# A change to a kernel

A Trainium2 kernel in raw Bass. Each change is traced through the code before it is run; then its result is given, and at the end why.

## The reference

~~~python
import numpy as np
import jax
import jax.numpy as jnp
def _softmax(x, axis=-1):
    return jax.nn.softmax(x, axis=axis)
def _gelu(x):
    return jax.nn.gelu(x, approximate=True)
def _silu(x):
    return jax.nn.silu(x)
def _sigmoid(x):
    return jax.nn.sigmoid(x)
def _layernorm(x, axis=-1, eps=1e-05):
    m = jnp.mean(x, axis=axis, keepdims=True)
    v = jnp.var(x, axis=axis, keepdims=True)
    return (x - m) / jnp.sqrt(v + eps)
def _scatter_add(tgt, idx, src, axis=0):
    return tgt.at[idx].add(src)
def _segment_sum(src, seg, n):
    return jax.ops.segment_sum(src, seg, n)
kernel_name = 'mk_rec_standalone_d1_rec_r8_f1486a'
def setup_inputs(seed: int=0):
    np.random.seed(seed)
    _w = jnp.asarray
    def _rec_inputs():
        import jax
        import jax.numpy as jnp
        _rk = jax.random.key(seed)
        r_feature = -0.0002422 + 0.999987 * jax.random.normal(jax.random.fold_in(_rk, 1), (2048, 200, 64), jnp.float32)
        return r_feature
    r_feature = _rec_inputs()
    def _L0_rec_setup():
        import jax, jax.numpy as jnp
        import numpy as np
        B, F, E = (256, 200, 64)
        key = jax.random.key(seed)
        k1, k2 = jax.random.split(key)
        feature = jax.random.normal(k1, (B, F, E), dtype=jnp.float32)
        weight = 0.01 * jax.random.normal(k2, (F, E, E), dtype=jnp.float32)
        return {'feature': feature, 'weight': weight}
    _L0_rec_all = _L0_rec_setup()
    _L0_rec_in = {k: v for k, v in _L0_rec_all.items() if k in ('weight',)}
    del _L0_rec_all
    return {'r_feature': r_feature, 'L0_rec_weight': _L0_rec_in['weight']}
def reference(r_feature, L0_rec_weight):
    import jax
    import jax.numpy as jnp
    def _L0_rec_ref(feature, weight):
        import jax, jax.numpy as jnp
        import numpy as np
        B, F, E = (256, 200, 64)
        bilinear = jnp.einsum('bie,ied->bid', feature, weight)
        out = jnp.einsum('bid,bjd->bij', bilinear, feature)
        return out
    y = _L0_rec_ref(r_feature, L0_rec_weight)
    return y
_drawn_inputs = setup_inputs
def setup_inputs(seed=0):
    import zlib
    import numpy as np
    out = dict(_drawn_inputs(seed))
    spreads = {}
    factors = {}
    for name, (base, spread) in spreads.items():
        noise = np.random.default_rng([zlib.crc32(name.encode()), seed]).standard_normal(out[name].shape)
        drawn = base * np.exp(spread * noise) if base else spread * noise
        out[name] = jnp.asarray(drawn.astype(out[name].dtype))
    for name, factor in factors.items():
        out[name] = (out[name] * factor).astype(out[name].dtype)
    return out
~~~

## The kernel

This version passes the check below.

~~~python
from contextlib import ExitStack
import concourse.bass as bass
from concourse import mybir
from concourse.alu_op_type import AluOpType as ALU
F32 = mybir.dt.float32
def feature_interaction(nc, feature, weight, out):
    B, F, E = feature.shape
    NB = 128
    BLOCKS = B // NB
    FH = F // 2
    C = 4
    R = 4
    NG = FH // C
    QUADS = NB // R
    PB = 2
    SETS_B = NB // PB
    XSLOTS = 5
    TILES = 3
    OSLOTS = 16
    REST = 8
    WSLOTS = 3
    WG = 2
    FA = FH // 16 * 16
    assert 2 * E == 128 and B % NB == 0 and FH % C == 0 and NG <= QUADS and R == 2 * PB
    assert PB * F <= 512 and C * NB == 512 and OSLOTS % REST == 0 and (BLOCKS * SETS_B) % OSLOTS == 0
    feature_v = feature.rearrange("b f e -> b (f e)")
    weight_v = weight.rearrange("(m h) e d -> h e m d", h=2)
    out_v = out.rearrange("b (m h) j -> m b (h j)", h=2)
    weighed_at = {t * 7 // 6: t for t in range(NG)}
    transposed_at = {k: t + 1 for k, t in weighed_at.items() if t + 1 < NG}
    transposed_at[QUADS - 1] = NG
    assert len(weighed_at) == NG and max(weighed_at) < QUADS - 2 and all(k >= t for k, t in weighed_at.items())
    ctx = ExitStack()
    with ctx:
        def sbuf(name, shape):
            return ctx.enter_context(nc.sbuf_tensor(name, shape, F32))
        def sem(name):
            return ctx.enter_context(nc.semaphore(name))
        w = sbuf("w", [128, FH, E])
        ident = sbuf("ident", [128, 128])
        x = sbuf("x", [128, XSLOTS, 2 * C * E])
        xt = sbuf("xt", [128, QUADS, QUADS, C, R])
        bl = sbuf("bl", [128, NB, NB])
        win = sbuf("win", [128, WSLOTS, R, F + 1])
        staging = sbuf("staging", [FH, OSLOTS, PB, 2, F])
        ps = [ctx.enter_context(nc.psum_tensor(f"ps{q}", [128, 2, 512], F32)) for q in range(TILES)]
        tp = ctx.enter_context(nc.psum_tensor("tp", [128, 512], F32))
        bp = ctx.enter_context(nc.psum_tensor("bp", [128, 512], F32))
        tp_first = [tp[:], ps[0][:, 0, :], ps[0][:, 1, :]]
        bp_first = [bp[:], ps[1][:, 0, :], ps[1][:, 1, :]]
        w_loaded = [sem(f"w_loaded{i}") for i in range((NG + WG - 1) // WG)]
        x_loaded = [sem(f"x_loaded{i}") for i in range(XSLOTS)]
        ident_zero = sem("ident_zero")
        ident_ready = sem("ident_ready")
        transposed = sem("transposed")
        xt_stored = sem("xt_stored")
        bilinear_done = sem("bilinear_done")
        bl_stored = sem("bl_stored")
        own_filled = sem("own_filled")
        win_filled = sem("win_filled")
        scores_done = sem("scores_done")
        staged_act = sem("staged_act")
        staged_dve = sem("staged_dve")
        out_written = [sem(f"out_written{i}") for i in range(OSLOTS)]
        rest_written = [sem(f"rest_written{i}") for i in range(OSLOTS // REST)]
        block = ctx.enter_context(nc.Block())
        def transpose_tile(n, t):
            return tp_first[t % 3] if n == 0 else tp[:]
        def bilinear_tile(n, t):
            return bp_first[t % 3] if n == 0 else bp[:]
        def group_of_xt(n, t):
            return xt[:, t, :, :, :] if n % 2 == 0 else xt[:, :, t, :, :]
        def quad_of_xt(n, k):
            return xt[:, 0:NG, k, :, :] if n % 2 == 0 else xt[:, k, 0:NG, :, :]
        def group_of_bl(n, t):
            if n % 2 == 0:
                return bl[:, C * t:C * (t + 1), :]
            return bl[:, :, C * t:C * (t + 1)]
        def rows_of_bl(n, b):
            return bl[:, 0:FH, b] if n % 2 == 0 else bl[:, b, 0:FH]
        def wait_staged(engine, s):
            if s % 2 == 0:
                engine.wait_ge(staged_act, s // 2 + 1)
            else:
                engine.wait_ge(staged_dve, s // 2 + 1)
        @block.sync
        def _(sp):
            def load_x(at):
                n, t = at // NG, at % NG
                if at >= XSLOTS:
                    sp.wait_ge(transposed, at - XSLOTS + 1)
                sp.dma_start(x[:, at % XSLOTS, :],
                             feature_v[n * NB:(n + 1) * NB, 2 * C * E * t:2 * C * E * (t + 1)]
                             ).then_inc(x_loaded[at % XSLOTS], 16)
            def load_w(i):
                ms = slice(WG * C * i, min(WG * C * (i + 1), FH))
                for h in range(2):
                    sp.dma_start(w[64 * h:64 * h + 64, ms, :], weight_v[h, :, ms, :]).then_inc(w_loaded[i], 16)
            def store(s):
                slot = s % OSLOTS
                wait_staged(sp, s)
                sp.dma_start(out_v[0:FA, PB * s:PB * (s + 1), :], staging[0:FA, slot]
                             ).then_inc(out_written[slot], 16)
                if s % REST == REST - 1:
                    wait_staged(sp, s - 1)
                    for p in range(FA, FH):
                        sp.dma_start(out_v[p:p + 1, PB * (s + 1 - REST):PB * (s + 1), :],
                                     staging[p:p + 1, slot + 1 - REST:slot + 1].rearrange(
                                         "p s b h j -> p (s b) (h j)")
                                     ).then_inc(rest_written[slot // REST], 16)
            for t in range(NG + XSLOTS):
                if t % WG == 0 and t < NG:
                    load_w(t // WG)
                load_x(t)
            for n in range(BLOCKS):
                for k in range(QUADS):
                    store(n * SETS_B + 2 * k)
                    store(n * SETS_B + 2 * k + 1)
                    if k in transposed_at:
                        at = (n + 1) * NG + transposed_at[k] + XSLOTS - 1
                        if at < BLOCKS * NG:
                            load_x(at)
            for slot in range(OSLOTS):
                uses = (BLOCKS * SETS_B - slot + OSLOTS - 1) // OSLOTS
                sp.wait_ge(out_written[slot], 16 * uses)
                if slot % REST == REST - 1:
                    sp.wait_ge(rest_written[slot // REST], 16 * (FH - FA) * uses)
        @block.gpsimd
        def _(pool):
            nc.gpsimd.memset(ident[:], 0.0).then_inc(ident_zero, 1)
            pool.wait_ge(ident_zero, 1)
            nc.gpsimd.affine_select(out=ident[:], in_=ident[:], compare_op=ALU.not_equal, fill=1.0,
                                    base=0, pattern=[[-1, 128]], channel_multiplier=1
                                    ).then_inc(ident_ready, 1)
        @block.tensor
        def _(pe):
            def transposes(at):
                n, t = at // NG, at % NG
                pe.wait_ge(x_loaded[at % XSLOTS], 16 * (at // XSLOTS + 1))
                if n:
                    pe.wait_ge(xt_stored, at)
                elif t >= 3:
                    pe.wait_ge(xt_stored, t - 2)
                for c in range(C):
                    last = nc.tensor.transpose(transpose_tile(n, t)[:, NB * c:NB * (c + 1)],
                                               x[:, at % XSLOTS, 2 * E * c:2 * E * (c + 1)], ident[:])
                last.then_inc(transposed, 1)
            def bilinear(n, t):
                at = n * NG + t
                pe.wait_ge(xt_stored, at + 1)
                if n == 0:
                    pe.wait_ge(w_loaded[t // WG], 32)
                    if t >= 3:
                        pe.wait_ge(bl_stored, t - 2)
                else:
                    pe.wait_ge(bl_stored, at)
                features = group_of_xt(n, t)
                for c in range(C):
                    for h in range(2):
                        last = nc.tensor.matmul(bilinear_tile(n, t)[64 * h:64 * h + 64, NB * c:NB * (c + 1)],
                                                w[64 * h:64 * h + 64, C * t + c, :],
                                                features[64 * h:64 * h + 64, :, c, :],
                                                start=True, stop=True)
                last.then_inc(bilinear_done, 1)
            def scores(n, k, i):
                s = n * SETS_B + 2 * k + i
                if k == 0 and i == 0:
                    pe.wait_ge(bl_stored, (n + 1) * NG)
                if i == 0:
                    pe.wait_ge(win_filled, n * QUADS + k + 1)
                if s >= TILES:
                    wait_staged(pe, s - TILES)
                for b in range(PB):
                    for h in range(2):
                        last = nc.tensor.matmul(ps[s % TILES][0:FH, h, F * b:F * (b + 1)],
                                                rows_of_bl(n, R * k + PB * i + b)[64 * h:64 * h + 64],
                                                win[64 * h:64 * h + 64, (n * QUADS + k) % WSLOTS, PB * i + b,
                                                    1 - h:1 - h + F],
                                                start=True, stop=True)
                last.then_inc(scores_done, 1)
            pe.wait_ge(ident_ready, 1)
            transposes(0)
            transposes(1)
            for t in range(NG):
                if t + 2 < NG:
                    transposes(t + 2)
                bilinear(0, t)
            transposes(NG)
            for n in range(BLOCKS):
                for k in range(QUADS):
                    scores(n, k, 0)
                    scores(n, k, 1)
                    if k in transposed_at and (n + 1) * NG + transposed_at[k] < BLOCKS * NG:
                        transposes((n + 1) * NG + transposed_at[k])
                    if k in weighed_at and n + 1 < BLOCKS:
                        bilinear(n + 1, weighed_at[k])
        def stage(engine, copy, staged, s):
            slot = s % OSLOTS
            engine.wait_ge(scores_done, s + 1)
            used = s // OSLOTS
            if used:
                engine.wait_ge(out_written[slot], 16 * used)
                engine.wait_ge(rest_written[slot // REST], 16 * (FH - FA) * used)
            copy(staging[:, slot, :, :, :].rearrange("p b h j -> p h b j"),
                 ps[s % TILES][0:FH, :, 0:PB * F].rearrange("p h (b j) -> p h b j", j=F)
                 ).then_inc(staged, 1)
        @block.scalar
        def _(act):
            def store_xt(at):
                n, t = at // NG, at % NG
                act.wait_ge(transposed, at + 1)
                if n:
                    act.wait_ge(bilinear_done, n * NG)
                    act.wait_ge(own_filled, (n - 1) * QUADS + t + 1)
                nc.scalar.copy(group_of_xt(n, t),
                               transpose_tile(n, t).rearrange("p (c k r) -> p k c r", c=C, r=R)
                               ).then_inc(xt_stored, 1)
            def store_bl(n, t):
                act.wait_ge(bilinear_done, n * NG + t + 1)
                if n:
                    act.wait_ge(scores_done, (n - 1) * SETS_B + 2 * t + 2)
                cells = "p (c b) -> p c b" if n % 2 == 0 else "p (c b) -> p b c"
                nc.scalar.copy(group_of_bl(n, t), bilinear_tile(n, t).rearrange(cells, c=C)
                               ).then_inc(bl_stored, 1)
            store_xt(0)
            store_xt(1)
            for t in range(NG):
                if t + 2 < NG:
                    store_xt(t + 2)
                store_bl(0, t)
            store_xt(NG)
            for n in range(BLOCKS):
                for k in range(QUADS):
                    stage(act, nc.scalar.copy, staged_act, n * SETS_B + 2 * k)
                    if k in transposed_at and (n + 1) * NG + transposed_at[k] < BLOCKS * NG:
                        store_xt((n + 1) * NG + transposed_at[k])
                    if k in weighed_at and n + 1 < BLOCKS:
                        store_bl(n + 1, weighed_at[k])
        @block.vector
        def _(dve):
            def fill_own(q):
                n, k = q // QUADS, q % QUADS
                if k == 0:
                    dve.wait_ge(xt_stored, (n + 1) * NG)
                if q >= WSLOTS:
                    dve.wait_ge(scores_done, 2 * (q - WSLOTS) + 2)
                nc.vector.tensor_copy(win[:, q % WSLOTS, :, 1:F + 1:2].rearrange("p r (g c) -> p r g c", c=C),
                                      quad_of_xt(n, k).rearrange("p g c r -> p r g c")
                                      ).then_inc(own_filled, 1)
            def fill_other(q):
                dve.wait_ge(own_filled, q + 1)
                slot = q % WSLOTS
                nc.vector.tensor_copy(win[64:128, slot, :, 0:F:2], win[0:64, slot, :, 1:F + 1:2])
                nc.vector.tensor_copy(win[0:64, slot, :, 2:F + 1:2], win[64:128, slot, :, 1:F + 1:2]
                                      ).then_inc(win_filled, 1)
            LAST = BLOCKS * QUADS
            for q in range(WSLOTS - 1):
                fill_own(q)
                if q:
                    fill_other(q - 1)
            for q in range(LAST):
                if q + WSLOTS - 1 < LAST:
                    fill_own(q + WSLOTS - 1)
                if q + WSLOTS - 2 < LAST:
                    fill_other(q + WSLOTS - 2)
                stage(dve, nc.vector.tensor_copy, staged_dve, 2 * q + 1)
def kernel(r_feature, L0_rec_weight):
    import numpy as np
    import concourse.bacc as bacc
    from concourse.bass_utils import run_bass_kernel_spmd
    nc = bacc.Bacc("TRN2", target_bir_lowering=False, num_devices=1, dynamic_dma_scratch_size=256)
    feature = np.ascontiguousarray(r_feature)
    weight = np.ascontiguousarray(L0_rec_weight)
    B, F, _ = feature.shape
    feature_dram = nc.dram_tensor("feature_dram", feature.shape, F32, kind="ExternalInput").ap()
    weight_dram = nc.dram_tensor("weight_dram", weight.shape, F32, kind="ExternalInput").ap()
    out_dram = nc.dram_tensor("out_dram", (B, F, F), F32, kind="ExternalOutput").ap()
    feature_interaction(nc, feature_dram, weight_dram, out_dram)
    done = run_bass_kernel_spmd(nc, [{"feature_dram": feature, "weight_dram": weight}], core_ids=[0])
    return done.results[0]["out_dram"]
~~~

## The check

Each version is built for the chip and then run in the instruction-level simulator with its race detector on. The run must end, and the outputs must be finite and agree with the reference within bounds. A version can fail by a data race, a semaphore race, a deadlock, NaN or inf, wrong values, a read of memory that it has not written, or a refusal by the build. The simulator fills memory that was never written with NaN and refuses most reads of bytes that still belong to an earlier tile.

## Change 1, to the kernel above

~~~diff
--- before.py
+++ after.py
@@ -10,26 +10,27 @@
     FH = F // 2
     C = 4
     R = 4
-    NG = FH // C
+    LINES = FH // C
+    GROUPS = [8] * (FH // 8) + [FH % 8]
+    NG = len(GROUPS)
     QUADS = NB // R
     PB = 2
     SETS_B = NB // PB
-    XSLOTS = 5
+    XSLOTS = 4
     TILES = 3
-    OSLOTS = 16
-    REST = 8
-    WSLOTS = 3
-    WG = 2
+    OSLOTS = 12
+    WSLOTS = 4
     FA = FH // 16 * 16
-    assert 2 * E == 128 and B % NB == 0 and FH % C == 0 and NG <= QUADS and R == 2 * PB
-    assert PB * F <= 512 and C * NB == 512 and OSLOTS % REST == 0 and (BLOCKS * SETS_B) % OSLOTS == 0
+    assert 2 * E == 128 and B % NB == 0 and FH % 8 == C and R == 2 * PB
+    assert PB * F <= 512 and OSLOTS % 2 == 0
     feature_v = feature.rearrange("b f e -> b (f e)")
     weight_v = weight.rearrange("(m h) e d -> h e m d", h=2)
     out_v = out.rearrange("b (m h) j -> m b (h j)", h=2)
-    weighed_at = {t * 7 // 6: t for t in range(NG)}
-    transposed_at = {k: t + 1 for k, t in weighed_at.items() if t + 1 < NG}
-    transposed_at[QUADS - 1] = NG
-    assert len(weighed_at) == NG and max(weighed_at) < QUADS - 2 and all(k >= t for k, t in weighed_at.items())
+    transposed_at = {4 * u + 4 + 2 * (u // 6): u for u in range(1, NG)}
+    weighed_at = {s + 2: u for s, u in transposed_at.items()}
+    weighed_at[4] = 0
+    transposed_at[SETS_B - 2] = NG
+    assert all(s >= 2 * min(2 * u + 1, LINES - 1) + 1 for s, u in weighed_at.items())
     ctx = ExitStack()
     with ctx:
         def sbuf(name, shape):
@@ -38,17 +39,14 @@
             return ctx.enter_context(nc.semaphore(name))
         w = sbuf("w", [128, FH, E])
         ident = sbuf("ident", [128, 128])
-        x = sbuf("x", [128, XSLOTS, 2 * C * E])
+        x = sbuf("x", [128, XSLOTS, 16 * E])
         xt = sbuf("xt", [128, QUADS, QUADS, C, R])
         bl = sbuf("bl", [128, NB, NB])
         win = sbuf("win", [128, WSLOTS, R, F + 1])
         staging = sbuf("staging", [FH, OSLOTS, PB, 2, F])
         ps = [ctx.enter_context(nc.psum_tensor(f"ps{q}", [128, 2, 512], F32)) for q in range(TILES)]
-        tp = ctx.enter_context(nc.psum_tensor("tp", [128, 512], F32))
-        bp = ctx.enter_context(nc.psum_tensor("bp", [128, 512], F32))
-        tp_first = [tp[:], ps[0][:, 0, :], ps[0][:, 1, :]]
-        bp_first = [bp[:], ps[1][:, 0, :], ps[1][:, 1, :]]
-        w_loaded = [sem(f"w_loaded{i}") for i in range((NG + WG - 1) // WG)]
+        made = ctx.enter_context(nc.psum_tensor("made", [128, 2, 512], F32))
+        w_loaded = [sem(f"w_loaded{i}") for i in range(NG)]
         x_loaded = [sem(f"x_loaded{i}") for i in range(XSLOTS)]
         ident_zero = sem("ident_zero")
         ident_ready = sem("ident_ready")
@@ -62,20 +60,27 @@
         staged_act = sem("staged_act")
         staged_dve = sem("staged_dve")
         out_written = [sem(f"out_written{i}") for i in range(OSLOTS)]
-        rest_written = [sem(f"rest_written{i}") for i in range(OSLOTS // REST)]
+        rest_written = [sem(f"rest_written{i}") for i in range(OSLOTS // 2)]
         block = ctx.enter_context(nc.Block())
-        def transpose_tile(n, t):
-            return tp_first[t % 3] if n == 0 else tp[:]
-        def bilinear_tile(n, t):
-            return bp_first[t % 3] if n == 0 else bp[:]
-        def group_of_xt(n, t):
+        def transpose_tile(n, u):
+            tile = ps[0] if n == 0 and u % 2 else made
+            cells = tile[:].rearrange("p l (k c r) -> p l k c r", c=C, r=R)
+            return cells[:, 0:GROUPS[u] // C]
+        def bilinear_tile(n, u):
+            return ps[1 + u % 2] if n == 0 else made
+        def line_of_xt(n, t):
             return xt[:, t, :, :, :] if n % 2 == 0 else xt[:, :, t, :, :]
+        def group_of_xt(n, u):
+            lines = slice(2 * u, 2 * u + GROUPS[u] // C)
+            if n % 2 == 0:
+                return xt[:, lines].rearrange("p l k c r -> p k l (c r)")
+            return xt[:, :, lines].rearrange("p k l c r -> p k l (c r)")
         def quad_of_xt(n, k):
-            return xt[:, 0:NG, k, :, :] if n % 2 == 0 else xt[:, k, 0:NG, :, :]
-        def group_of_bl(n, t):
+            return xt[:, 0:LINES, k, :, :] if n % 2 == 0 else xt[:, k, 0:LINES, :, :]
+        def group_of_bl(n, u):
             if n % 2 == 0:
-                return bl[:, C * t:C * (t + 1), :]
-            return bl[:, :, C * t:C * (t + 1)]
+                return bl[:, 8 * u:8 * u + GROUPS[u], :]
+            return bl[:, :, 8 * u:8 * u + GROUPS[u]]
         def rows_of_bl(n, b):
             return bl[:, 0:FH, b] if n % 2 == 0 else bl[:, b, 0:FH]
         def wait_staged(engine, s):
@@ -86,45 +91,38 @@
         @block.sync
         def _(sp):
             def load_x(at):
-                n, t = at // NG, at % NG
+                n, u = at // NG, at % NG
                 if at >= XSLOTS:
                     sp.wait_ge(transposed, at - XSLOTS + 1)
-                sp.dma_start(x[:, at % XSLOTS, :],
-                             feature_v[n * NB:(n + 1) * NB, 2 * C * E * t:2 * C * E * (t + 1)]
+                size = 2 * E * GROUPS[u]
+                sp.dma_start(x[:, at % XSLOTS, 0:size],
+                             feature_v[n * NB:(n + 1) * NB, 16 * E * u:16 * E * u + size]
                              ).then_inc(x_loaded[at % XSLOTS], 16)
-            def load_w(i):
-                ms = slice(WG * C * i, min(WG * C * (i + 1), FH))
+            def load_w(u):
+                ms = slice(8 * u, 8 * u + GROUPS[u])
                 for h in range(2):
-                    sp.dma_start(w[64 * h:64 * h + 64, ms, :], weight_v[h, :, ms, :]).then_inc(w_loaded[i], 16)
+                    sp.dma_start(w[64 * h:64 * h + 64, ms, :], weight_v[h, :, ms, :]).then_inc(w_loaded[u], 16)
             def store(s):
                 slot = s % OSLOTS
                 wait_staged(sp, s)
                 sp.dma_start(out_v[0:FA, PB * s:PB * (s + 1), :], staging[0:FA, slot]
                              ).then_inc(out_written[slot], 16)
-                if s % REST == REST - 1:
-                    wait_staged(sp, s - 1)
-                    for p in range(FA, FH):
-                        sp.dma_start(out_v[p:p + 1, PB * (s + 1 - REST):PB * (s + 1), :],
-                                     staging[p:p + 1, slot + 1 - REST:slot + 1].rearrange(
-                                         "p s b h j -> p (s b) (h j)")
-                                     ).then_inc(rest_written[slot // REST], 16)
-            for t in range(NG + XSLOTS):
-                if t % WG == 0 and t < NG:
-                    load_w(t // WG)
-                load_x(t)
+            for u in range(NG + 1 + XSLOTS):
+                if u < NG:
+                    load_w(u)
+                load_x(u)
             for n in range(BLOCKS):
-                for k in range(QUADS):
-                    store(n * SETS_B + 2 * k)
-                    store(n * SETS_B + 2 * k + 1)
-                    if k in transposed_at:
-                        at = (n + 1) * NG + transposed_at[k] + XSLOTS - 1
+                for s in range(SETS_B):
+                    store(n * SETS_B + s)
+                    if s in transposed_at:
+                        at = (n + 1) * NG + transposed_at[s] + XSLOTS
                         if at < BLOCKS * NG:
                             load_x(at)
             for slot in range(OSLOTS):
                 uses = (BLOCKS * SETS_B - slot + OSLOTS - 1) // OSLOTS
                 sp.wait_ge(out_written[slot], 16 * uses)
-                if slot % REST == REST - 1:
-                    sp.wait_ge(rest_written[slot // REST], 16 * (FH - FA) * uses)
+                if slot % 2:
+                    sp.wait_ge(rest_written[slot // 2], 16 * uses)
         @block.gpsimd
         def _(pool):
             nc.gpsimd.memset(ident[:], 0.0).then_inc(ident_zero, 1)
@@ -132,34 +130,44 @@
             nc.gpsimd.affine_select(out=ident[:], in_=ident[:], compare_op=ALU.not_equal, fill=1.0,
                                     base=0, pattern=[[-1, 128]], channel_multiplier=1
                                     ).then_inc(ident_ready, 1)
+            def store_rest(s):
+                slot = s % OSLOTS
+                wait_staged(pool, s - 1)
+                wait_staged(pool, s)
+                nc.gpsimd.dma_start(out_v[FA:FH, PB * (s - 1):PB * (s + 1), :],
+                                    staging[FA:FH, slot - 1:slot + 1].rearrange("p s b h j -> p (s b) (h j)")
+                                    ).then_inc(rest_written[slot // 2], 16)
+            for s in range(1, BLOCKS * SETS_B, 2):
+                store_rest(s)
         @block.tensor
         def _(pe):
             def transposes(at):
-                n, t = at // NG, at % NG
+                n, u = at // NG, at % NG
                 pe.wait_ge(x_loaded[at % XSLOTS], 16 * (at // XSLOTS + 1))
                 if n:
                     pe.wait_ge(xt_stored, at)
-                elif t >= 3:
-                    pe.wait_ge(xt_stored, t - 2)
-                for c in range(C):
-                    last = nc.tensor.transpose(transpose_tile(n, t)[:, NB * c:NB * (c + 1)],
+                    pe.wait_ge(bl_stored, at)
+                elif u >= 2:
+                    pe.wait_ge(xt_stored, u - 1)
+                for c in range(GROUPS[u]):
+                    last = nc.tensor.transpose(transpose_tile(n, u)[:, c // C, :, c % C, :],
                                                x[:, at % XSLOTS, 2 * E * c:2 * E * (c + 1)], ident[:])
                 last.then_inc(transposed, 1)
-            def bilinear(n, t):
-                at = n * NG + t
+            def bilinear(n, u):
+                at = n * NG + u
                 pe.wait_ge(xt_stored, at + 1)
                 if n == 0:
-                    pe.wait_ge(w_loaded[t // WG], 32)
-                    if t >= 3:
-                        pe.wait_ge(bl_stored, t - 2)
+                    pe.wait_ge(w_loaded[u], 32)
+                    if u >= 2:
+                        pe.wait_ge(bl_stored, u - 1)
                 else:
                     pe.wait_ge(bl_stored, at)
-                features = group_of_xt(n, t)
-                for c in range(C):
+                for c in range(GROUPS[u]):
+                    m = 8 * u + c
                     for h in range(2):
-                        last = nc.tensor.matmul(bilinear_tile(n, t)[64 * h:64 * h + 64, NB * c:NB * (c + 1)],
-                                                w[64 * h:64 * h + 64, C * t + c, :],
-                                                features[64 * h:64 * h + 64, :, c, :],
+                        last = nc.tensor.matmul(bilinear_tile(n, u)[64 * h:64 * h + 64, c // 4, NB * (c % 4):NB * (c % 4 + 1)],
+                                                w[64 * h:64 * h + 64, m, :],
+                                                line_of_xt(n, m // C)[64 * h:64 * h + 64, :, m % C, :],
                                                 start=True, stop=True)
                 last.then_inc(bilinear_done, 1)
             def scores(n, k, i):
@@ -181,61 +189,61 @@
             pe.wait_ge(ident_ready, 1)
             transposes(0)
             transposes(1)
-            for t in range(NG):
-                if t + 2 < NG:
-                    transposes(t + 2)
-                bilinear(0, t)
+            for u in range(NG):
+                bilinear(0, u)
+                if u + 2 < NG:
+                    transposes(u + 2)
             transposes(NG)
             for n in range(BLOCKS):
-                for k in range(QUADS):
-                    scores(n, k, 0)
-                    scores(n, k, 1)
-                    if k in transposed_at and (n + 1) * NG + transposed_at[k] < BLOCKS * NG:
-                        transposes((n + 1) * NG + transposed_at[k])
-                    if k in weighed_at and n + 1 < BLOCKS:
-                        bilinear(n + 1, weighed_at[k])
+                for s in range(SETS_B):
+                    scores(n, s // 2, s % 2)
+                    if s in transposed_at and (n + 1) * NG + transposed_at[s] < BLOCKS * NG:
+                        transposes((n + 1) * NG + transposed_at[s])
+                    if s in weighed_at and n + 1 < BLOCKS:
+                        bilinear(n + 1, weighed_at[s])
         def stage(engine, copy, staged, s):
             slot = s % OSLOTS
             engine.wait_ge(scores_done, s + 1)
             used = s // OSLOTS
             if used:
                 engine.wait_ge(out_written[slot], 16 * used)
-                engine.wait_ge(rest_written[slot // REST], 16 * (FH - FA) * used)
+                engine.wait_ge(rest_written[slot // 2], 16 * used)
             copy(staging[:, slot, :, :, :].rearrange("p b h j -> p h b j"),
                  ps[s % TILES][0:FH, :, 0:PB * F].rearrange("p h (b j) -> p h b j", j=F)
                  ).then_inc(staged, 1)
         @block.scalar
         def _(act):
             def store_xt(at):
-                n, t = at // NG, at % NG
+                n, u = at // NG, at % NG
                 act.wait_ge(transposed, at + 1)
+                lines = GROUPS[u] // C
                 if n:
                     act.wait_ge(bilinear_done, n * NG)
-                    act.wait_ge(own_filled, (n - 1) * QUADS + t + 1)
-                nc.scalar.copy(group_of_xt(n, t),
-                               transpose_tile(n, t).rearrange("p (c k r) -> p k c r", c=C, r=R)
+                    act.wait_ge(own_filled, (n - 1) * QUADS + 2 * u + lines)
+                nc.scalar.copy(group_of_xt(n, u), transpose_tile(n, u).rearrange("p l k c r -> p k l (c r)")
                                ).then_inc(xt_stored, 1)
-            def store_bl(n, t):
-                act.wait_ge(bilinear_done, n * NG + t + 1)
+            def store_bl(n, u):
+                act.wait_ge(bilinear_done, n * NG + u + 1)
                 if n:
-                    act.wait_ge(scores_done, (n - 1) * SETS_B + 2 * t + 2)
+                    act.wait_ge(scores_done, (n - 1) * SETS_B + 4 * u + GROUPS[u] // 2)
                 cells = "p (c b) -> p c b" if n % 2 == 0 else "p (c b) -> p b c"
-                nc.scalar.copy(group_of_bl(n, t), bilinear_tile(n, t).rearrange(cells, c=C)
-                               ).then_inc(bl_stored, 1)
+                rows = bilinear_tile(n, u)[:].rearrange("p a c -> p (a c)")[:, 0:NB * GROUPS[u]]
+                nc.scalar.copy(group_of_bl(n, u), rows.rearrange(cells, b=NB)).then_inc(bl_stored, 1)
             store_xt(0)
             store_xt(1)
-            for t in range(NG):
-                if t + 2 < NG:
-                    store_xt(t + 2)
-                store_bl(0, t)
+            for u in range(NG):
+                store_bl(0, u)
+                if u + 2 < NG:
+                    store_xt(u + 2)
             store_xt(NG)
             for n in range(BLOCKS):
-                for k in range(QUADS):
-                    stage(act, nc.scalar.copy, staged_act, n * SETS_B + 2 * k)
-                    if k in transposed_at and (n + 1) * NG + transposed_at[k] < BLOCKS * NG:
-                        store_xt((n + 1) * NG + transposed_at[k])
-                    if k in weighed_at and n + 1 < BLOCKS:
-                        store_bl(n + 1, weighed_at[k])
+                for s in range(SETS_B):
+                    if s % 2 == 0:
+                        stage(act, nc.scalar.copy, staged_act, n * SETS_B + s)
+                    if s in transposed_at and (n + 1) * NG + transposed_at[s] < BLOCKS * NG:
+                        store_xt((n + 1) * NG + transposed_at[s])
+                    if s in weighed_at and n + 1 < BLOCKS:
+                        store_bl(n + 1, weighed_at[s])
         @block.vector
         def _(dve):
             def fill_own(q):
@@ -268,7 +276,7 @@
     import numpy as np
     import concourse.bacc as bacc
     from concourse.bass_utils import run_bass_kernel_spmd
-    nc = bacc.Bacc("TRN2", target_bir_lowering=False, num_devices=1, dynamic_dma_scratch_size=256)
+    nc = bacc.Bacc("TRN2", target_bir_lowering=False, num_devices=1, dynamic_dma_scratch_size=2048)
     feature = np.ascontiguousarray(r_feature)
     weight = np.ascontiguousarray(L0_rec_weight)
     B, F, _ = feature.shape
~~~

### Trace

1. The diff, in order.
- Constants: LINES=25, GROUPS=twelve 8s and a 4, NG=13, XSLOTS=4, OSLOTS=12, WSLOTS=4. REST and WG go.
- Schedules are keyed by set s: transposed_at = 8,12,16,20,24,30,34,38,42,46,50,56 for u=1..12, and 62→13. weighed_at = 4→0, 10,14,18,22,26,32,36,40,44,48,52,58.
- x slots hold 1024 floats. PSUM `made` (2 banks) replaces tp and bp. There are 13 w_loaded and 6 rest_written semaphores.
- Tile helpers: transposes land in (k c r) order, and groups span two lines.
- sync: new load_x sizes, load_w keyed by u, preload of 18, rest stores removed.
- gpsimd: new `store_rest` DMAs.
- tensor: transposes and bilinear with new waits and order.
- scalar: store_xt and store_bl on groups. DMA scratch goes from 256 to 2048.

2. Space. w 25600, ident 512, x 4·1024·4=16384, xt 65536, bl 65536, win 4·4·201·4=12864, staging 12·3200=38400: total 224832. With 2048 scratch it is 226880, under 229376. The earlier total was 25600+512+10240+131072+9648+51200+256=228528, so the new one is smaller. PSUM: three ps tiles and `made`, 2 banks each, 8 banks exactly. The asserts hold: 100%8=4; s=4≥3 for u=0; 58≥49 for u=12.

3. x ring. Load `at` waits `transposed >= at-3`, so transpose at-4 has finished reading. The preload ends at at=17, waiting for 14; PE's prologue issues transposes 0..13, exactly 14. The first in-loop load is 13+1+4=18 at s=8, waiting for 15, which is transpose 14, issued by PE after scores 8. Then s=12 gives 19, s=62 gives 30, and the next block's s=8 gives 31: no gap. Each x_loaded semaphore has one load in flight. For u=12 the source ends at 12288+512=12800=200·64.

4. Prologue PSUM. PE runs T0(made) T1(ps0) B0(ps1) T2(made) B1(ps2) T3(ps0) and so on; ACT runs X0 X1 L0 X2 L1 X3. T2 waits xt_stored≥1 (X0 has read made); T3 waits 2 (X1 has read ps0). B2 waits bl_stored≥1, B3 waits 2. Can ACT block PE? X2 follows L0, which needs only B0, issued before T2. ACT ends L11, L12, X13; PE ends B12, T13. T13 waits xt_stored≥13 and bl_stored≥13, so scores 0, 1, 2 find ps0..ps2 free. The ps0 read by X11 is covered already by B11's wait xt_stored≥12.

5. Is one `made` safe for both uses in later blocks? T(at) waits xt_stored≥at and bl_stored≥at: every earlier X and L has read it. B(at) waits xt_stored≥at+1: the transpose in the same banks has been copied out. PE order at s is B0@4, T1@8, B1@10, ..., T12@56, B12@58, T0'@62; each T lies after the preceding B. No key is in both dictionaries. Both banks are closed by full-tile waits, so no bank collision is left.

6. Transpose layout. The output `[:, c // C, :, c % C, :]` has shape [128,32,4], offsets 16k+4c+r, 128 elements matching b=4k+r. Is a stepped PSUM output legal? The Trainium skill (PSUM) limits the mis-addressing of stepped transpose outputs to 1- and 2-byte elements; these are fp32. The offset within the bank reaches at most 511. Whether the transpose builder takes a 3-D output is not printed. The four starts in a bank clear bits only and nothing accumulates.

7. store_xt. Source and destination are both p k l (c r), shape [128,32,2,16] or l=1. (c r) merges: steps 4 and 1. Three free dimensions, like the earlier copy's. Line 2u+l, c = m%4 agrees with `line_of_xt(n, m // C)`; m=99 gives line 24. quad_of_xt reads 25 lines, all written.

8. xt overwrite. Block N group u writes the lines that are quads 2u and 2u+1 of block N-1. `own_filled >= (n-1)*32+2u+lines` covers exactly them (u=12: 25 → quad 24). Bilinear reads are closed by bilinear_done≥13N. Could X0' at s=62 deadlock? It needs quads 0 and 1 of the next block; DVE fills them at q=29 and 30. Quad 0 needs X12, on ACT at s=56, which needs own_filled 25 of the current block, long done. Its fill also needs scores of q-4 only. The chain moves.

9. store_bl. Bilinear output lies at bank c//4, column 128(c%4), so flattening [128,2,512] gives c·128+b; 1024 or 512 columns are read, all written. One ScalarE read spans two banks; the skill's errata page says one instruction may read several PSUM banks. Destination slots 8u..8u+7 belong to sets 4u..4u+3 of the preceding block: scores_done≥64(N-1)+4u+4; last group 48+2=50. s=4 for u=0 has scores 0..3 issued. PE scores of a block wait for bl_stored≥13(n+1).

10. win with 4 slots. fill_own(q+3) at trip q waits scores_done≥2q for q≥1, set before stage(2q+1). PE needs staged up to 2q-4 and win_filled≥q for those scores: the fills and the odd sets' staging are all earlier on DVE, the even sets' staging is on ACT. The prologue fills own 0..2 and other 0..1; trip 0 adds own 3 and other 2. Order holds.

11. Staging. Slot parity equals s parity since 12 is even. The removed rest stores had wait_staged(s-1) on SP; `store_rest` carries waits for s-1 and s. It reads slots slot-1 and slot, partitions 96..99, [4,4,400] on both sides, DRAM rows disjoint from [0:96]. stage(s) waits out_written[slot]≥16·used and rest_written[slot//2]≥16·used before rewriting. Can two DMAs share a count? The next one on a semaphore needs restaging, which waited for the full count. Final waits: 1024 sets, slots 0..3 used 86 times, others 85; slot 3 gives 1032//12=86, slot 5 gives 1030//12=85. They agree.

12. The Pool DMA ring. 512 DMAs go through SWDGE with 2048 bytes of scratch; each moves 16 runs of 1600 bytes. The skill warns of too many descriptors for the carveout but gives no count for this size. A few dozen descriptors each is small, yet this remains an unseen line. Memset and affine_select precede them and touch only ident.

13. Weights. Two DMAs per w_loaded[u], and the wait is for 32, the full sum. T(u+2) follows B(u), which needs w(u), issued before load_x(u); load_x(u) waits at most for T(u-4). No cycle.

14. Weighing: no ordering fault was found. The riskiest new access is `made`, shared by transposes and bilinear products; the added `pe.wait_ge(bl_stored, at)` beside `xt_stored` closes it. What remains is builder acceptance of the 3-D transpose output and the small SWDGE ring. The forecast is a pass.

Verdict before the run: it passes the check (chance of passing: 80 in 100).

### Result

The version passed the check. It also gave the right result on a Trainium2 chip.

## Why change 1 passed

A near version produced NaN or inf:

~~~text
output 0 (2048, 200, 200): relative error nan (under 2e-2 is asked for); farthest at (2040, 192, 0): nan for -0.4443124532699585; 12800 of 81920000 elements are not finite
~~~

From that version to this one (the hunks that bear on the fault; 8 others are left out):

~~~diff
--- before.py
+++ after.py
@@ -17,18 +17,18 @@
     PB = 2
     SETS_B = NB // PB
-    XSLOTS = 5
-    TILES = 2
+    XSLOTS = 4
+    TILES = 3
     OSLOTS = 12
-    REST = 6
     WSLOTS = 4
     FA = FH // 16 * 16
     assert 2 * E == 128 and B % NB == 0 and FH % 8 == C and R == 2 * PB
-    assert PB * F <= 512 and OSLOTS % REST == 0
+    assert PB * F <= 512 and OSLOTS % 2 == 0
     feature_v = feature.rearrange("b f e -> b (f e)")
     weight_v = weight.rearrange("(m h) e d -> h e m d", h=2)
     out_v = out.rearrange("b (m h) j -> m b (h j)", h=2)
-    weighed_at = {3 + 14 * u // 3: u for u in range(NG)}
-    transposed_at = {s + i: (u + 1, i - 1) for s, u in weighed_at.items() if u + 1 < NG for i in (1, 2)}
-    transposed_at.update({SETS_B - 2: (NG, 0), SETS_B - 1: (NG, 1)})
+    transposed_at = {4 * u + 4 + 2 * (u // 6): u for u in range(1, NG)}
+    weighed_at = {s + 2: u for s, u in transposed_at.items()}
+    weighed_at[4] = 0
+    transposed_at[SETS_B - 2] = NG
     assert all(s >= 2 * min(2 * u + 1, LINES - 1) + 1 for s, u in weighed_at.items())
     ctx = ExitStack()
@@ -102,12 +108,5 @@
                 sp.dma_start(out_v[0:FA, PB * s:PB * (s + 1), :], staging[0:FA, slot]
                              ).then_inc(out_written[slot], 16)
-                if s % REST == REST - 1:
-                    wait_staged(sp, s - 1)
-                    for p in range(FA, FH):
-                        sp.dma_start(out_v[p:p + 1, PB * (s + 1 - REST):PB * (s + 1), :],
-                                     staging[p:p + 1, slot + 1 - REST:slot + 1].rearrange(
-                                         "p s b h j -> p (s b) (h j)")
-                                     ).then_inc(rest_written[slot // REST], 16)
-            for u in range(NG + XSLOTS):
+            for u in range(NG + 1 + XSLOTS):
                 if u < NG:
                     load_w(u)
@@ -123,6 +122,6 @@
                 uses = (BLOCKS * SETS_B - slot + OSLOTS - 1) // OSLOTS
                 sp.wait_ge(out_written[slot], 16 * uses)
-                if slot % REST == REST - 1:
-                    sp.wait_ge(rest_written[slot // REST], 16 * (FH - FA) * uses)
+                if slot % 2:
+                    sp.wait_ge(rest_written[slot // 2], 16 * uses)
         @block.gpsimd
         def _(pool):
@@ -132,23 +131,27 @@
                                     base=0, pattern=[[-1, 128]], channel_multiplier=1
                                     ).then_inc(ident_ready, 1)
+            def store_rest(s):
+                slot = s % OSLOTS
+                wait_staged(pool, s - 1)
+                wait_staged(pool, s)
+                nc.gpsimd.dma_start(out_v[FA:FH, PB * (s - 1):PB * (s + 1), :],
+                                    staging[FA:FH, slot - 1:slot + 1].rearrange("p s b h j -> p (s b) (h j)")
+                                    ).then_inc(rest_written[slot // 2], 16)
+            for s in range(1, BLOCKS * SETS_B, 2):
+                store_rest(s)
         @block.tensor
         def _(pe):
-            def transposes(at, part):
+            def transposes(at):
                 n, u = at // NG, at % NG
-                if part == 0:
-                    pe.wait_ge(x_loaded[at % XSLOTS], 16 * (at // XSLOTS + 1))
-                    if n:
-                        pe.wait_ge(xt_stored, at)
-                    elif u >= 2:
-                        pe.wait_ge(xt_stored, u - 1)
-                half = GROUPS[u] // 2
-                for c in range(half * part, half * (part + 1)):
-                    for q in range(2):
-                        batches = slice(64 * q, 64 * q + 64)
-                        last = nc.tensor.transpose(transpose_tile(n, u)[:, q, 64 * c:64 * (c + 1)],
-                                                   x[batches, at % XSLOTS, 2 * E * c:2 * E * (c + 1)],
-                                                   ident[batches, batches])
-                if part == 1:
-                    last.then_inc(transposed, 1)
+                pe.wait_ge(x_loaded[at % XSLOTS], 16 * (at // XSLOTS + 1))
+                if n:
+                    pe.wait_ge(xt_stored, at)
+                    pe.wait_ge(bl_stored, at)
+                elif u >= 2:
+                    pe.wait_ge(xt_stored, u - 1)
+                for c in range(GROUPS[u]):
+                    last = nc.tensor.transpose(transpose_tile(n, u)[:, c // C, :, c % C, :],
+                                               x[:, at % XSLOTS, 2 * E * c:2 * E * (c + 1)], ident[:])
+                last.then_inc(transposed, 1)
             def bilinear(n, u):
                 at = n * NG + u
~~~

The easiest place to break is the tail of the output. With `OSLOTS = 12` the assert `(BLOCKS * SETS_B) % OSLOTS == 0` is gone, and 1024 sets leave a remainder of 4. Partitions `FA` to `FH` (96 to 99) are written by a separate store, which must still reach set 1023. `for s in range(1, BLOCKS * SETS_B, 2)` with `PB * (s - 1):PB * (s + 1)` does that: 1024 is even, so the last pair is sets 1022 and 1023.

The near version stored these rows only under `if s % REST == REST - 1` with `REST = 6`. It last fires at s = 1019, so sets 1020 to 1023 get none. These are batches 2040 to 2047, rows 192 to 199: 8 · 8 · 200 = 12800 elements, exactly the message's count, and (2040, 192, 0) is the first of them. The simulator's NaN fill of unwritten memory gives the NaN. The near version's final waits ask slots 5 and 11 for 85 uses each, and 85 rest stores happened on each, so the run ended normally. The rule comes from the code: a store issued once per n sets needs n to divide 1024, or a flush. The original kernel's 8 did divide it, guarded by its assert.

The trace in hindsight. The forecast was right. Step 11 came nearest: it counted 1024 sets, 86 uses for slots 0 to 3 and 85 for the others, and checked the pair `slot-1` and `slot`. It did not ask whether the rest stores reach the last set, nor note the dropped divisibility assert; step 14 ranked `made` as the riskiest access instead. Step 6 left open the builder's acceptance of the 3-D transpose output, and step 12 the descriptor ring at 2048 bytes; both rested on unseen lines, and the simulator and chip results settle them for this kernel.

To carry over. When a change alters ring size or how many sets share one batched store, divide the total number of sets by the batch and check that the last partial batch is stored. Final waits that count only full batches can be met while output rows remain unwritten.
